# A change to a kernel

A Trainium2 kernel in raw Bass. Each change is traced through the code before it is run; then its result is given, and at the end why.

## The inputs

The reference program's inputs, by name, type and shape:

~~~text
x: float32 [16, 64, 256]
ctx_768: float32 [16, 1024, 192]
L0_xattn_Wq: float32 [256, 256]
L0_xattn_bq: float32 [256]
L0_xattn_Wk: float32 [256, 192]
L0_xattn_bk: float32 [256]
L0_xattn_Wv: float32 [256, 192]
L0_xattn_bv: float32 [256]
L0_attn_w_qkv: float32 [256, 768]
L0_attn_ln_w: float32 [256]
L0_attn_w_proj: float32 [256, 256]
L0_ffn_gate_w: float32 [8, 256]
L0_ffn_w1: float32 [8, 256, 704]
L0_ffn_w2: float32 [8, 704, 256]
L0_ffn_w3: float32 [8, 256, 704]
L0_ffn_sw1: float32 [256, 384]
L0_ffn_sw2: float32 [384, 256]
L0_ffn_sw3: float32 [256, 384]
L1_xattn_Wq: float32 [256, 256]
L1_xattn_bq: float32 [256]
L1_xattn_Wkv: float32 [512, 192]
L1_xattn_bkv: float32 [512]
L1_xattn_Wo: float32 [256, 256]
L1_xattn_bo: float32 [256]
L1_attn_attention_mask: int32 [4, 512]
L1_attn_ln_attn_g: float32 [256]
L1_attn_ln_attn_b: float32 [256]
L1_attn_Wq: float32 [256, 256]
L1_attn_bq: float32 [256]
L1_attn_Wk: float32 [256, 256]
L1_attn_bk: float32 [256]
L1_attn_Wv: float32 [256, 256]
L1_attn_bv: float32 [256]
L1_attn_ln_conv_g: float32 [256]
L1_attn_ln_conv_b: float32 [256]
L1_attn_conv_w: float32 [256, 64, 4]
L1_attn_conv_b: float32 [256]
L1_attn_ln_boom_g: float32 [256]
L1_attn_ln_boom_b: float32 [256]
L1_attn_Wb: float32 [1024, 256]
L1_attn_bb: float32 [1024]
L1_attn_Wu: float32 [256, 1024]
L1_attn_bu: float32 [256]
L1_ffn_router_W: float32 [256, 8]
L1_ffn_router_b: float32 [8]
L1_ffn_W1: float32 [8, 256, 1024]
L1_ffn_b1: float32 [8, 1024]
L1_ffn_W2: float32 [8, 1024, 256]
L1_ffn_b2: float32 [8, 256]
L2_xattn_Wq: float32 [256, 512]
L2_xattn_Wk: float32 [192, 512]
L2_xattn_Wv: float32 [192, 512]
L2_xattn_Wo: float32 [512, 256]
L2_xattn_bo: float32 [256]
L2_attn_theta_log: float32 [128]
L2_attn_nu_log: float32 [128]
L2_attn_gamma_log: float32 [128]
L2_attn_B_re: float32 [128, 256]
L2_attn_B_im: float32 [128, 256]
L2_attn_C_re: float32 [256, 128]
L2_attn_C_im: float32 [256, 128]
L2_attn_D: float32 [256]
L2_ffn_Wg: float32 [256, 8]
L2_ffn_bg: float32 [8]
L2_ffn_W1: float32 [8, 256, 1024]
L2_ffn_W2: float32 [8, 256, 1024]
L2_ffn_W3: float32 [8, 1024, 256]
L3_xattn_Wq: float32 [256, 512]
L3_xattn_Wk: float32 [192, 512]
L3_xattn_Wv: float32 [192, 512]
L3_xattn_Wo: float32 [512, 256]
L3_xattn_bo: float32 [256]
L3_attn_in_proj_w: float32 [256, 1024]
L3_attn_conv_w: float32 [512, 1, 3]
L3_attn_conv_b: float32 [512]
L3_attn_x_proj_w: float32 [512, 544]
L3_attn_dt_proj_w: float32 [512, 512]
L3_attn_dt_proj_b: float32 [512]
L3_attn_out_proj_w: float32 [512, 256]
L3_attn_A_log: float32 [512, 16]
L3_attn_D_param: float32 [512]
L3_ffn_k0: bool [512, 1024]
L3_ffn_k1: bool [1024, 1024]
L3_ffn_k2: bool [1024, 256]
L3_ffn_s0: float32 []
L3_ffn_s1: float32 []
L3_ffn_s2: float32 []
~~~

## The kernel

This version passes the check below. Parts that the changes do not touch are left out, as marked.

~~~python
import concourse.bass as bass
from concourse import mybir
from contextlib import ExitStack
F32 = mybir.dt.float32
BF16 = mybir.dt.bfloat16
U8 = mybir.dt.uint8
I32 = mybir.dt.int32
ALU = mybir.AluOpType
ACT = mybir.ActivationFunctionType
AX = mybir.AxisListType
P = 128
B, S, D = 16, 64, 256
T = B * S
NT = T // P
DC = D // P
# ... lines 16 to 18 left out
HALF = 512
class Chip:
    SEMS = 24
    def __init__(self, nc):
        self.nc = nc
        self.sets = [[nc.alloc_semaphore(f"stage_{s}_{n}") for n in range(self.SEMS)] for s in range(2)]
        self.stages = self.names = 0
        self.folded = nc.alloc_semaphore("residual_folded")
        self.abs_ready = nc.alloc_semaphore("abs_ready")
        self.rows_cleared = nc.alloc_semaphore("rows_cleared")
# ... lines 29 to 34 stand in the diff
        self.mine = list(chip.sets[chip.stages % 2])
        self.other = chip.sets[(chip.stages + 1) % 2]
        self.first = chip.stages == 0
        chip.stages += 1
        self.stack = ExitStack()
# ... lines 40 to 44 left out
    def sbuf(self, *shape, dtype=F32):
        self.chip.names = n = self.chip.names + 1
        return self.stack.enter_context(self.nc.sbuf_tensor(f"buf{n}", list(shape), dtype))
    def psum(self, *shape):
        self.chip.names = n = self.chip.names + 1
        return self.stack.enter_context(self.nc.psum_tensor(f"acc{n}", list(shape), F32))
    def sems(self, n):
        return [self.mine.pop() for _ in range(n)]
# ... lines 53 to 61 left out
def begin(chip, X, xn, xnT, ident, loads, sets=()):
    layer_norm(chip, X, xnT, ident, keep=xn, sets=sets, loads=loads)
class Chain:
    def __init__(self, eng, sem, base=0):
        self.eng, self.sem, self.base, self.n = eng, sem, base, 0
    def link(self, ins):
        self.n += 1
        ins.then_inc(self.sem, 1)
        self.eng.wait_ge(self.sem, self.base + self.n)
def layer_norm(chip, src, dstT, ident, eps=1e-5, keep=None, gain=None, sets=(), loads=()):
    nc = chip.nc
    with Stage(chip) as st:
# ... lines 74 to 77 left out
        xn = keep if keep is not None else st.sbuf(P, NT, D)
        turned = [[st.psum(P, HALF) for h in range(2)] for c in range(DC)]
# ... lines 80 to 82 left out
        block = st.block()
# ... lines 84 to 152 left out
def matmul_jobs(chip, jobs, loads, setup=None, nbanks=6, then=None):
    nc = chip.nc
    with Stage(chip) as st:
        banks = [st.psum(P, HALF) for _ in range(nbanks)]
        loaded, prepared, filled, act_done, dve_done, steps, act_steps, pool_steps = st.sems(8)
        done = {"act": act_done, "dve": dve_done, "steps": steps, "act_steps": act_steps, "pool_steps": pool_steps}
        then = then or {}
        turn, counts = [], {"act": 0, "dve": 0}
        for _, _, on, _ in jobs:
            counts[on] += 1
            turn.append(counts[on])
        block = st.block()
        @block.sync
        def _(sync):
            st.clear_other_set(sync)
            for dst, src in loads[0::2]:
                sync.dma_start(dst, src).then_inc(loaded, 16)
        @block.tensor
        def _(pe):
# ... lines 172 to 175 left out
            for n, (pairs, (r, w), on, write) in enumerate(jobs):
                if n >= nbanks:
                    before = jobs[n - nbanks][2]
# ... lines 179 to 212 left out
            def _(pool):
                then["pool"](pool, done)
def rows(r):
    return r if isinstance(r, slice) else slice(0, r)
def copy_out(dst):
    def write(eng, acc):
        return eng.copy(dst, acc) if is_scalar_engine(eng) else eng.tensor_copy(dst, acc)
    return write
def is_scalar_engine(eng):
    return eng.engine == mybir.EngineType.Activation
def halves(h):
    return slice(h * HALF, (h + 1) * HALF)
def lru(chip, X, xn, xnT, ident, w):
    nc = chip.nc
    HID = 128
    with ExitStack() as es:
        def sb(*shape):
            chip.names = n = chip.names + 1
            return es.enter_context(nc.sbuf_tensor(f"lru{n}", list(shape), F32))
# ... lines 232 to 248 left out
            def _(sync):
                st.clear_other_set(sync)
# ... lines 251 to 288 left out
        jobs = []
        for dst, wt in ((re[0], Bre), (im[0], Bim)):
            for h in range(2):
                def write(eng, acc, dst=dst, h=h):
                    return eng.activation(dst[:, halves(h)], acc, ACT.Copy, scale=g[:, 0:1])
# ... lines 294 to 299 left out
            def _(sync):
                st.clear_other_set(sync)
# ... lines 302 to 319 left out
        jobs = []
        for j in range(NT):
            def write(eng, acc, j=j):
                return eng.tensor_tensor(X[:, j, :], X[:, j, :], acc, ALU.add)
# ... lines 324 to 329 left out
        block = st.block()
        @block.vector
        def _(dve):
            for dst, value in sets:
                dve.memset(dst, value).then_inc(cleared, 1)
            dve.wait_ge(cleared, len(sets))
# ... lines 336 to 346 left out
        turned, written = st.sems(2)
        block = st.block()
        @block.sync
        def _(sync):
            st.clear_other_set(sync)
# ... lines 352 to 361 left out
        def _(dve):
            for j in range(NT):
                dve.wait_ge(turned, j + 1)
                write(dve, j, banks[j % 4][:, 0:D]).then_inc(written, 1)
def buffers(chip, es):
    def sb(*shape, dtype=F32):
        chip.names = n = chip.names + 1
        return es.enter_context(chip.nc.sbuf_tensor(f"buf{n}", list(shape), dtype))
    return sb
def tile(j):
    return slice(j * P, (j + 1) * P)
def binary_mlp(chip, X, xn, xnT, ident, w):
    F = 1024
    FC = F // P
    with ExitStack() as es:
        sb = buffers(chip, es)
        W0, W1, W2 = sb(P, DC, F), sb(P, FC, F), sb(P, FC, D)
# ... lines 379 to 390 left out
                def _(sync):
                    st.clear_other_set(sync)
                @block.scalar
                def _(act):
                    act.activation(W2[:, :, :], k2[:, :, :], ACT.Copy, scale=2.0, bias=-1.0)
                    act.activation(W1[:, 0:4, :], k1[:, 0:4, :], ACT.Copy, scale=2.0, bias=-1.0)
# ... lines 397 to 404 left out
            def write(eng, acc):
                if is_scalar_engine(eng):
                    return eng.activation(dst, acc, ACT.Relu, scale=sc[:, n:n + 1])
                return eng.tensor_scalar(dst, acc, sc[:, n:n + 1], 0.0, ALU.mult, ALU.max)
            return write
        jobs = []
        for n, (wt, src, kc, dst) in enumerate(((W0, xnT, DC, h1), (W1, h1, FC, h2))):
# ... lines 412 to 418 left out
            def write(eng, acc, j=j):
                return eng.scalar_tensor_tensor(out=X[:, j, :], in0=acc, scalar=sc[:, 2:3], in1=X[:, j, :],
                                                op0=ALU.mult, op1=ALU.add)
# ... lines 422 to 424 left out
    K, F = 4, 1024
# ... lines 426 to 428 left out
        sb = buffers(chip, es)
        H = sb(P, NT, D)
        aT = sb(P, DC, T)
        ones = sb(1, P)
# ... lines 433 to 452 left out
                    def write(eng, acc, c=c, h=h):
                        return eng.activation(convT[:, c, halves(h)], acc, ACT.Identity, bias=cb[:, c:c + 1])
# ... lines 455 to 459 left out
        layer_norm(chip, H, aT, ident, gain=(w["ln_attn_g"], w["ln_attn_b"]))
# ... lines 461 to 468 left out
                        def write(eng, acc, dst=dst, n=n, m=m, h=h):
                            b = bqkv[:, n, m:m + 1]
                            if is_scalar_engine(eng):
                                return eng.activation(dst[:, m, halves(h)], acc, ACT.Identity, bias=b)
                            return eng.tensor_scalar(dst[:, m, halves(h)], acc, b, None, ALU.add)
# ... lines 474 to 480 left out
                def _(sync):
                    st.clear_other_set(sync)
# ... lines 483 to 499 left out
        layer_norm(chip, H, aT, ident, gain=(w["ln_boom_g"], w["ln_boom_b"]))
        g = sb(P, FC, T)
        jobs = []
        for h in range(2):
            for m in range(FC):
                def write(eng, acc, m=m, h=h):
                    return eng.activation(g[:, m, halves(h)], acc, ACT.Gelu, bias=bb[:, m:m + 1])
                jobs.append(([(Wb[:, c, tile(m)], aT[:, c, halves(h)]) for c in range(DC)], (P, HALF), "act", write))
        matmul_jobs(chip, jobs, [])
        jobs = []
        for j in range(NT):
            def write(eng, acc, j=j):
                eng.tensor_tensor(X[:, j, :], X[:, j, :], H[:, j, :], ALU.add).then_inc(chip.folded, 1)
                eng.wait_ge(chip.folded, j + 1)
                return eng.tensor_tensor(X[:, j, :], X[:, j, :], acc, ALU.add)
# ... lines 515 to 517 left out
E = 8
def peeled(eng, n, first=1, last=0):
    yield from range(first)
    if n - last > first:
        with eng.Fori(first, n - last) as i:
            yield i
    yield from range(n - last, n)
def later(step, least):
    return step >= least if isinstance(step, int) else True
# ... lines 527 to 529 left out
        sb = buffers(chip, es)
# ... lines 531 to 533 left out
        ones = sb(1, P)
        begin(chip, X, xn, xnT, ident, loads + [(lower[:, :], w["lower"].partition_broadcast(P))],
              [(ones[:, :], 1.0)])
        jobs = []
        for j in range(NT):
            def write(eng, acc, j=j):
                return eng.tensor_copy(logits[:, j, :], acc)
# ... lines 541 to 549 left out
            def _(sync):
                st.clear_other_set(sync)
            @block.scalar
            def _(act):
                act.wait_ge(shifted, 1)
                act.activation(ex[:, :, :], ex[:, :, :], ACT.Exp).then_inc(exp_done, 1)
# ... lines 556 to 580 left out
TILES = 26
def routing_tables(sb, w):
    tables = {"tri": sb(P, P), "lower": sb(P, E * E), "tile_rows": sb(P, TILES), "tile_no": sb(P, TILES)}
    return tables, [(t[:, :], w[n] if n == "tri" else w[n].partition_broadcast(P)) for n, t in tables.items()]
def routed_experts(chip, X, xn, xnT, ident, choice, chosen, K, tables, width, gated, loads_of, shared=None):
    nc = chip.nc
    bias = not gated
    M = -(-width // P)
    last = width - (M - 1) * P
    UP = 2 if gated else 1
    RING = 4
    with ExitStack() as es:
        sb = buffers(chip, es)
        pos, picked = sb(P, NT, E), sb(P, NT, E)
        before = sb(P, NT + 1, E)
        count, tiles, base, grid = sb(P, E), sb(P, E), sb(P, E), sb(P, TILES * E)
        tri, lower, tile_rows, tile_no = (tables[n] for n in ("tri", "lower", "tile_rows", "tile_no"))
        ones, tile_expert = sb(P, P), sb(P, TILES)
        expert_int, rounds_int = sb(1, TILES, dtype=I32), sb(1, 1, dtype=I32)
        row, scale = sb(P, K, NT), sb(P, K, NT)
# ... lines 601 to 606 left out
        flat = "p j e -> p (j e)"
        jobs = [([(ones[:, :], before[:, NT, :])], (P, E), "dve", copy_out(count[:, :])),
                ([(tri[:, :], chosen[:, :, :].rearrange(flat)), (ones[:, :], before[:, 0:NT, :].rearrange(flat))],
                 (P, NT * E), "dve", copy_out(pos[:, :, :].rearrange(flat)))]
        matmul_jobs(chip, jobs, [], setup=prefixes)
# ... lines 612 to 615 left out
            def _(sync):
                st.clear_other_set(sync)
# ... lines 618 to 652 left out
        with Stage(chip) as st:
# ... lines 654 to 671 left out
            if shared:
                s1, s3, s2, hid_s = shared
                MS = s2.shape[1]
# ... lines 675 to 702 left out
                def tokens(n, x):
                    wait_past(sync, turned, n - 1)
                    sync.dma_start(rows_in[x][:, :], chip.sent[bass.ds(n, 1)].rearrange("o p d -> (o p) d")
                                   ).then_inc(row_in[x], 16)
# ... lines 707 to 776 left out
            def _(act):
                def take_out(n, x):
                    act.wait_ge(turned, n + 1)
                    wait_past(act, up_filled, (n - 1) * M)
                    act.copy(taken[x][:, :, :], acc_turn[:, :, :]).then_inc(taken_ready, 1)
# ... lines 782 to 817 left out
            def _(dve):
# ... lines 819 to 864 left out
                for j in range(NT):
                    if j % 2 == 0:
                        dve.wait_ge(gathered[j // 2], got + 32 * K)
                    for k in range(K):
                        if k:
                            dve.wait_ge(weighed, (3 if K == 2 else 1) + j + 1)
                        dve.scalar_tensor_tensor(out=X[:, j, :], in0=back[:, j, k, :], scalar=scale[:, k, j:j + 1],
                                                 in1=X[:, j, :], op0=ALU.mult, op1=ALU.add
                                                 ).then_inc(weighed if k == 0 else hid_ready, 1)
def shared_and_routed(chip, X, xn, xnT, ident, w):
    HID, SH = 704, 384
    with ExitStack() as es:
        sb = buffers(chip, es)
        choice, chosen, gate = sb(P, NT, E), sb(P, NT, E), sb(P, DC, E)
        MS = SH // P
# ... lines 880 to 892 left out
        routed_experts(chip, X, xn, xnT, ident, choice, chosen, 2, tables, HID, True, loads_of, (s1, s3, s2, hid_s))
def top1_experts(chip, X, xn, xnT, ident, w):
    with ExitStack() as es:
        sb = buffers(chip, es)
        choice, chosen, gate, gb = sb(P, NT, E), sb(P, NT, E), sb(P, DC, E), sb(1, E)
        tables, table_loads = routing_tables(sb, w)
        route(chip, X, xn, xnT, ident, gate, gb, 1, "all", w, choice, chosen,
              [(gate[:, :, :], w["router_W"]), (gb[:, :], w["router_b"])] + table_loads)
        def loads_of(x, e, Wup, Wdn, b_up, b_dn):
            one = bass.ds(e, 1)
            return ([(Wup[x][0][:, :, :], w["W1"][one].rearrange("o p k n -> p (o k) n"))],
                    [(b_up[x][:, :], w["b1"][one].rearrange("o p m -> p (o m)")),
                     (Wdn[x][:, :, :], w["W2"][one].rearrange("o p k n -> p (o k) n")),
# ... lines 906 to 1065 stand in the diff
    R = HT * S
    N = heads // HT
    BL = 2 if N > 1 else 4
    U = BL * N
    PAIR = 2 * N
    ROUNDS, G = B // BL, B * N
    K1 = q1.shape[0]
    NB = 2 if N > 1 else 4
    with Stage(chip) as st:
# ... lines 1075 to 1086 left out
        acc_m0, acc_m1, acc_y = acc_my[:, 0:R], acc_my[0:C1, R:2 * R], acc_my[:, D:2 * D]
        ctx_in = st.sems(NB)
        (ones_ready, staged, scores_ready, max_ready, probs_ready, probs_turned, turned_copied, mixed_filled,
         inverse_ready, mixed_ready, mixed_turned, mixed_copied, y_filled, added) = st.sems(14)
        block = st.block()
# ... lines 1092 to 1181 left out
        def _(act):
            def body(i, u, g):
# ... lines 1184 to 1191 left out
                if live(g, 3):
                    v = (u - 3) % U
                    h0, at = v % N * HT, (v // N) % 2 * S
# ... lines 1195 to 1203 left out
        def _(dve):
# ... lines 1205 to 1207 left out
            def body(i, u, g):
# ... lines 1209 to 1217 left out
                if live(g, 4) and (u - 4) % PAIR == PAIR - 1:
                    p = i * (U // PAIR) + (u - 3 - PAIR) // PAIR
                    at = bass.ds(p, 1)
# ... lines 1221 to 1236 left out
        sb = buffers(chip, es)
        qT, q0, q1 = sb(P, DC, T), sb(P, 1, T), sb(C1 + 1, 1, T)
        Wq, Wk, bq = sb(P, DC, D), sb(P, DC, CC + 1), sb(P, DC)
        out0, out1, bv, ones = sb(P, 1, D), sb(C1, 1, D), sb(1, D), sb(1, P)
# ... lines 1241 to 1243 left out
        jobs = []
        for m in range(DC):
            for h in range(2):
                def write(eng, acc, m=m, h=h):
                    return eng.tensor_scalar(qT[:, m, halves(h)], acc, bq[:, m:m + 1], D ** -0.5, ALU.add, ALU.mult)
                jobs.append(([(Wq[:, k, tile(m)], xnT[:, k, halves(h)]) for k in range(DC)], (P, HALF), "dve", write))
        matmul_jobs(chip, jobs, [])
        jobs = []
# ... lines 1252 to 1272 left out
        acc_y = st.psum(P, HALF)
# ... lines 1274 to 1276 left out
        block = st.block()
# ... lines 1278 to 1292 left out
        def _(pool):
            pool.tensor_tensor(X[:, :, :], X[:, :, :], bias[:, :].unsqueeze(1).broadcast_to([P, NT, D]), ALU.add
                               ).then_inc(biased, 1)
# ... lines 1296 to 1399 left out
            def add(g):
                if g == 0:
                    dve.wait_ge(biased, 1)
                dve.wait_ge(y_filled, g + 1)
                dve.tensor_tensor(X[:, g, :], X[:, g, :], acc_y[:, 0:L], ALU.add).then_inc(added, 1)
# ... lines 1405 to 1416 left out
def eight_head_xattn(chip, X, xn, xnT, ident, w):
    HEADS, DH = 8, 64
# ... lines 1419 to 1421 left out
        sb = buffers(chip, es)
# ... lines 1423 to 1434 left out
                    def write(eng, acc, m=m, h=h):
                        dst = qT[:, m, halves(h)]
                        if is_scalar_engine(eng):
                            return eng.activation(dst, acc, ACT.Copy, scale=DH ** -0.5)
                        return eng.tensor_scalar(dst, acc, DH ** -0.5, None, ALU.mult)
# ... lines 1440 to 1448 left out
                            def write(eng, acc, qd=qd, n=2 * i + e, h=h):
                                dst = qd[:, 8 * h:8 * h + 8, n, :]
                                src = acc.rearrange("p (b s) -> p b s", s=S)
                                return eng.copy(dst, src) if is_scalar_engine(eng) else eng.tensor_copy(dst, src)
# ... lines 1453 to 1471 left out
    RING = 8
    K1 = C1 + 1
    with ExitStack() as es:
        sb = buffers(chip, es)
# ... lines 1476 to 1483 left out
        jobs = []
# ... lines 1485 to 1679 left out
                def add(g):
                    if g == 0:
                        dve.wait_ge(biased, 1)
                    dve.wait_ge(y_filled, g + 1)
                    dve.tensor_tensor(X[:, g, :], X[:, g, :], acc_y, ALU.add).then_inc(added, 1)
# ... lines 1685 to 1703 left out
def selective_scan(chip, X, xn, xnT, ident, w):
    nc = chip.nc
    CH, NS = 512, 16
    C = CH // P
    with ExitStack() as es:
        sb = buffers(chip, es)
# ... lines 1710 to 1712 left out
        early = es.enter_context(ExitStack())
# ... lines 1714 to 1726 left out
                    def write(eng, acc, m=m, h=h):
                        if m < C:
                            return eng.tensor_copy(up[:, m, 8 * h:8 * h + 8, 1:S + 1],
                                                   acc.rearrange("p (b s) -> p b s", s=S))
                        return eng.activation(gate[:, m - C, halves(h)], acc, ACT.Silu)
# ... lines 1732 to 1803 left out
        with Stage(chip) as st:
# ... lines 1805 to 1878 left out
            def _(pe):
                for i, x, s, c, n in rounds(pe):
                    pe.wait_ge(out_ready, n + 1)
                    first = isinstance(s, int) and s == 0
                    last = isinstance(s, int) and s == NS - 1
# ... lines 1884 to 1886 left out
        jobs = []
        for j in range(NT):
            def write(eng, acc, j=j):
                return eng.tensor_tensor(X[:, j, :], X[:, j, :], acc, ALU.add)
            jobs.append(([(u[:, k, tile(j)], Wo[:, k, :]) for k in range(C)], (P, D), "dve", write))
        matmul_jobs(chip, jobs, [])
def turn_to_features(chip, pairs, ident):
    with Stage(chip) as st:
        banks = [st.psum(P, HALF) for _ in range(6)]
        turned, act_done, dve_done = st.sems(3)
        block = st.block()
        units = [(src, dst, c, h) for src, dst in pairs for c in range(DC) for h in range(2)]
        @block.sync
        def _(sync):
            st.clear_other_set(sync)
# ... lines 1902 to 1910 left out
        def _(act):
            for n, (src, dst, c, h) in enumerate(units):
                if n % 2 == 0:
                    act.wait_ge(turned, n + 1)
                    act.copy(dst[:, c, halves(h)], banks[n % 6][:, :]).then_inc(act_done, 1)
        @block.vector
        def _(dve):
            for n, (src, dst, c, h) in enumerate(units):
                if n % 2 == 1:
                    dve.wait_ge(turned, n + 1)
                    dve.tensor_copy(dst[:, c, halves(h)], banks[n % 6][:, :]).then_inc(dve_done, 1)
def local_attention(chip, X, xn, xnT, ident, w):
    nc = chip.nc
    DH = 16
    N = D // DH // 2
    BL = 2
    ROUNDS = B // BL
    with ExitStack() as es:
        sb = buffers(chip, es)
# ... lines 1930 to 1932 left out
        with ExitStack() as inner:
# ... lines 1934 to 1965 left out
            def root(act, done):
                act.wait_ge(done["steps"], 6)
                act.activation(std[:, :, :], ms[:, :, :], ACT.Sqrt).then_inc(done["act_steps"], 1)
            matmul_jobs(chip, jobs, [], then={"dve": normalise, "act": root})
            turn_to_features(chip, ((qk[0], qT), (qk[1], kT)), ident)
        with Stage(chip) as st:
# ... lines 1972 to 1977 left out
            scale, scaled = st.sbuf(P, D), st.sbuf(P, D)
# ... lines 1979 to 1981 left out
            acc_o, acc_y = st.psum(P, HALF), st.psum(P, HALF)
            acc_mixed, acc_scale = acc_o[:, 0:D], acc_o[:, D:2 * D]
            (always, staged, scored, shifted, exp_done, turned, turned_copied, mixed_filled, mixed_ready,
             values_ready, spread_ready, scale_ready, scaled_ready, y_filled, added, score_steps, norm_steps
             ) = st.sems(17)
            block = st.block()
            def steps(eng, body):
                for i in peeled(eng, ROUNDS, 3):
# ... lines 1990 to 1994 left out
                return lag <= g < B + lag if isinstance(g, int) else True
            @block.sync
            def _(sync):
                st.clear_other_set(sync)
                for scratch in (chip.sent_rows, chip.done_rows):
# ... lines 2000 to 2005 stand in the diff
                    if live(g, 0):
                        if later(g, 2):
                            pool.wait_ge(scored, g - 1)
                        for c in range(DC):
                            for s in range(2):
                                q = N // DC
                                pool.tensor_tensor(
                                    a[x][:, c * q:(c + 1) * q, s, :],
                                    qT[:, c:c + 1, bass.ds(g * S, S)].broadcast_to([P, q, S]),
                                    pairs_mask[:, :, s:s + 1].broadcast_to([P, q, S]), ALU.mult).then_inc(staged, 1)
                    if live(g, 1):
                        if later(g, 3):
                            pool.wait_ge(mixed_filled, g - 2)
                        pool.tensor_copy(values[(x + 1) % 2][:, :], v[:, bass.ds(g - 1, 1), :].rearrange(
# ... lines 2020 to 2079 left out
            def _(dve):
                dve.memset(total[0][:, :], 0.0).then_inc(always, 1)
                def body(i, x, g):
# ... lines 2083 to 2106 left out
                    if live(g, 2):
                        y = x % 2
                        dve.wait_ge(mixed_filled, g - 1)
                        dve.tensor_copy(scale[:, :], acc_scale).then_inc(scale_ready, 1)
                        dve.wait_ge(scale_ready, g - 1)
                        dve.tensor_tensor(scaled[:, :], acc_mixed, scale[:, :], ALU.mult).then_inc(scaled_ready, 1)
                        dve.wait_ge(scaled_ready, g - 1)
                        if y == 0 and later(g, 4):
                            dve.wait_ge(y_filled, i - 1)
# ... lines 2116 to 2118 left out
                        if y == 1:
                            at = bass.ds(i - 1, 1)
                            dve.wait_ge(y_filled, i)
                            dve.tensor_tensor(X[:, at, :].rearrange("p o d -> p (o d)"),
                                              X[:, at, :].rearrange("p o d -> p (o d)"), acc_y[:, 0:D], ALU.add
                                              ).then_inc(added, 1)
                steps(dve, body)
def program(nc, w, out, stages):
    chip = Chip(nc)
    with ExitStack() as es:
        X = es.enter_context(nc.sbuf_tensor("x_tokens", [P, NT, D], F32))
        xn = es.enter_context(nc.sbuf_tensor("xn_tokens", [P, NT, D], F32))
        xnT = es.enter_context(nc.sbuf_tensor("xn_features", [P, DC, T], F32))
        ident = es.enter_context(nc.sbuf_tensor("identity", [P, P], F32))
# ... lines 2133 to 2138 stand in the diff
            block = st.block()
            @block.vector
            def _(dve):
                dve.memset(zeros[:, :], 0.0).then_inc(zeroed, 1)
            @block.sync
            def _(sync):
                st.clear_other_set(sync)
                sync.dma_start(X[:, :, :], w["x"]).then_inc(loaded, 16)
                sync.dma_start(ident[:, :], w["identity"]).then_inc(loaded, 16)
                sync.wait_ge(zeroed, 1)
                sync.wait_ge(loaded, 32)
# ... lines 2150 to 2152 left out
        for s in stages:
            LAYERS[s](chip, X, xn, xnT, ident, sub(s + "_"))
        with Stage(chip) as st:
            stored = nc.alloc_semaphore("x_stored")
            block = st.block()
            @block.sync
            def _(sync):
                st.clear_other_set(sync)
                sync.dma_start(out, X[:, :, :]).then_inc(stored, 16)
                sync.wait_ge(stored, 16)
LAYERS = {"L0_attn": local_attention, "L3_attn": selective_scan, "L1_xattn": sixteen_head_xattn, "L0_xattn": one_head_xattn, "L2_xattn": eight_head_xattn, "L3_xattn": eight_head_xattn, "L0_ffn": shared_and_routed, "L1_ffn": top1_experts, "L2_ffn": capacity_experts, "L2_attn": lru, "L3_ffn": binary_mlp, "L1_attn": conv_pool_mlp}
STAGES = ["L0_xattn", "L0_attn", "L0_ffn", "L1_xattn", "L1_attn", "L1_ffn", "L2_xattn", "L2_attn", "L2_ffn", "L3_xattn", "L3_attn", "L3_ffn"]
def layouts(inputs):
# ... lines 2166 to 2231 left out
    def per_expert(m):
        return m.reshape(E, -1, P, m.shape[-1]).transpose(0, 2, 1, 3)
# ... lines 2234 to 2237 left out
    whole = a[p + "w2"].shape[1] // P * P
# ... lines 2239 to 2243 left out
    o[p + "W1"], o[p + "W2"] = per_expert(a[p + "W1"]), per_expert(a[p + "W2"])
    o[p + "b1"] = a[p + "b1"].reshape(E, -1, P).transpose(0, 2, 1)
    o[p + "b2"] = a[p + "b2"]
    p = "L2_ffn_"
    o[p + "Wg"], o[p + "bg"] = kpn(a[p + "Wg"]), a[p + "bg"].reshape(1, E)
# ... lines 2249 to 2255 stand in the diff
        o[q + "tile_no"] = np.arange(TILES, dtype=np.float32)
    return o
def kernel(**inputs):
    import numpy as np
    import concourse.bacc as bacc
# ... lines 2261 to 2263 left out
    for name, a in layouts(inputs).items():
        a = np.ascontiguousarray(a)
        arrays[f"in_{name}"] = a
        w[name] = nc.dram_tensor(f"in_{name}", a.shape, mybir.dt.from_np(a.dtype), kind="ExternalInput").ap()
    out = nc.dram_tensor("out_0", (P, NT, D), F32, kind="ExternalOutput").ap()
    program(nc, w, out, STAGES)
    r = run(nc, [arrays], core_ids=[0])
    got = np.asarray(r.results[0]["out_0"])
    return got.transpose(1, 0, 2).reshape(B, S, D)
~~~

## The check

Each version is built for the chip and then run in the instruction-level simulator with its race detector on. The run must end, and the outputs must be finite and agree with the reference within bounds. A version can fail by a data race, a semaphore race, a deadlock, NaN or inf, wrong values, a read of memory that it has not written, or a refusal by the build. The simulator fills memory that was never written with NaN and refuses most reads of bytes that still belong to an earlier tile.

## Change 1, to the kernel above

~~~diff
--- before.py
+++ after.py
@@ -29,6 +29,9 @@
         self.scattered = nc.alloc_semaphore("rows_scattered")
         self.gathered = [nc.alloc_semaphore(f"rows_gathered_{n}") for n in range(4)]
         self.moved = 0
+        self.slots_cleared = nc.alloc_semaphore("slots_cleared")
+        self.slots_scattered = nc.alloc_semaphore("slots_scattered")
+        self.slots_gathered = [nc.alloc_semaphore(f"slots_gathered_{n}") for n in range(4)]
 class Stage:
     def __init__(self, chip):
         self.chip, self.nc = chip, chip.nc
@@ -906,160 +909,235 @@
                      (b_dn[x][:, :], w["b2"][one].rearrange("o d -> (o d)").partition_broadcast(P))])
         routed_experts(chip, X, xn, xnT, ident, choice, chosen, 1, tables, 1024, False, loads_of)
 def capacity_experts(chip, X, xn, xnT, ident, w):
+    nc = chip.nc
     HID = 1024
     M = HID // P
     CAP = int(T / E * 1.25)
     HC = CAP // 2
+    SLOTS = E * CAP
+    K = 2
+    RING = 4
     with ExitStack() as es:
         sb = buffers(chip, es)
         choice, chosen, gate, gb = sb(P, NT, E), sb(P, NT, E), sb(P, DC, E), sb(1, E)
-        slot, before = sb(P, NT, E), sb(P, NT, E)
-        tri, ones, iota = sb(P, P), sb(P, P), sb(P, CAP)
+        slot, before, spill = sb(P, NT, E), sb(P, NT, E), sb(P, NT, E)
+        tri, ones, firsts = sb(P, P), sb(P, P), sb(P, 3 * E)
+        row, scale = sb(P, K, NT), sb(P, K, NT)
+        to_int, from_int = sb(P, K, NT, dtype=I32), sb(P, K, NT, dtype=I32)
         route(chip, X, xn, xnT, ident, gate, gb, 2, "chosen", w, choice, chosen,
               [(gate[:, :, :], w["Wg"]), (gb[:, :], w["bg"]), (tri[:, :], w["tri"]),
-               (iota[:, :], w["iota"].partition_broadcast(P))])
+               (firsts[:, :], w["firsts"].partition_broadcast(P))])
         def prefixes(dve, chain):
             dve.memset(ones[:, :], 1.0)
             chain.link(dve.memset(before[:, 0, :], 0.0))
             for j in range(1, NT):
                 chain.link(dve.tensor_tensor(before[:, j, :], before[:, j - 1, :], chosen[:, j - 1, :], ALU.add))
         flat = "p j e -> p (j e)"
-        def write(eng, acc):
-            return eng.tensor_tensor(slot[:, :, :].rearrange(flat), acc, chosen[:, :, :].rearrange(flat), ALU.mult)
+        def places(dve, done):
+            c = Chain(dve, done["pool_steps"])
+            c.link(dve.engine_nop())
+            dve.wait_ge(done["dve"], 1)
+            full = [P, NT, E]
+            c.link(dve.tensor_scalar(spill[:, :, :], slot[:, :, :], CAP + 0.5, None, ALU.is_gt))
+            c.link(dve.tensor_tensor(spill[:, :, :], spill[:, :, :],
+                                     firsts[:, E:2 * E].unsqueeze(1).broadcast_to(full), ALU.mult))
+            c.link(dve.tensor_tensor(slot[:, :, :], slot[:, :, :], spill[:, :, :], ALU.add))
+            c.link(dve.tensor_tensor(slot[:, :, :], slot[:, :, :],
+                                     firsts[:, 0:E].unsqueeze(1).broadcast_to(full), ALU.add))
+            c.link(dve.tensor_tensor(slot[:, :, :], slot[:, :, :], chosen[:, :, :], ALU.mult))
+            c.link(dve.tensor_tensor(spill[:, :, :], chosen[:, :, :],
+                                     firsts[:, 2 * E:3 * E].unsqueeze(1).broadcast_to(full), ALU.mult))
+            c.link(dve.tensor_reduce(row[:, 0, :], spill[:, :, :], AX.X, ALU.max))
+            c.link(dve.tensor_tensor(spill[:, :, :], spill[:, :, :], row[:, 0, :].unsqueeze(2).broadcast_to(full),
+                                     ALU.is_equal))
+            c.link(dve.tensor_tensor(before[:, :, :], spill[:, :, :], slot[:, :, :], ALU.mult))
+            c.link(dve.tensor_reduce(row[:, 0, :], before[:, :, :], AX.X, ALU.add))
+            c.link(dve.tensor_reduce(row[:, 1, :], slot[:, :, :], AX.X, ALU.add))
+            c.link(dve.tensor_tensor(row[:, 1, :], row[:, 1, :], row[:, 0, :], ALU.subtract))
+            c.link(dve.tensor_scalar(row[:, :, :], row[:, :, :], -1.0, None, ALU.add))
+            c.link(dve.tensor_copy(to_int[:, :, :], row[:, :, :]))
+            c.link(dve.tensor_scalar(row[:, 0, :], row[:, 0, :], float(SLOTS), None, ALU.min))
+            c.link(dve.tensor_scalar(row[:, 1, :], row[:, 1, :], float(SLOTS - CAP), None, ALU.min))
+            dve.tensor_copy(from_int[:, :, :], row[:, :, :])
         jobs = [([(tri[:, :], chosen[:, :, :].rearrange(flat)), (ones[:, :], before[:, :, :].rearrange(flat))],
-                 (P, NT * E), "dve", write)]
-        matmul_jobs(chip, jobs, [], setup=prefixes)
+                 (P, NT * E), "dve", copy_out(slot[:, :, :].rearrange(flat)))]
+        matmul_jobs(chip, jobs, [], setup=prefixes, then={"dve": places})
         with Stage(chip) as st:
             W1, W2 = ([st.sbuf(P, DC, HID) for _ in range(2)] for _ in range(2))
             W3 = [st.sbuf(P, M, D) for _ in range(2)]
-            cur, scale = ([st.sbuf(P, NT) for _ in range(2)] for _ in range(2))
-            hot = [st.sbuf(P, NT, CAP) for _ in range(2)]
-            hotT = st.sbuf(HC, 2, T)
-            taken = st.sbuf(P, DC, CAP)
-            sil, hid = st.sbuf(P, M, CAP), st.sbuf(P, M, CAP)
-            given = st.sbuf(HC, 2, D)
-            acc_take, acc_out = st.psum(P, DC, HALF // 2), st.psum(HC, 2, D)
-            acc_turn = [st.psum(P, HALF) for _ in range(2)]
-            acc_up = [st.psum(P, 2, HALF // 2) for _ in range(2)]
-            acc_y = [st.psum(P, HALF) for _ in range(2)]
-            weights_in = st.sems(2)
-            (cols_ready, cur_steps, hot_ready, take_filled, taken_ready, turned, turn_copied, up_filled, silu_done,
-             hid_ready, out_filled, given_ready, y_filled, added) = st.sems(14)
+            rows_in = [st.sbuf(HC, 2, D) for _ in range(2)]
+            taken = [st.sbuf(P, DC, CAP) for _ in range(2)]
+            sil, hid = st.sbuf(P, RING, CAP), st.sbuf(P, M, CAP)
+            out = st.sbuf(P, DC, CAP)
+            given = [st.sbuf(HC, 2, D) for _ in range(2)]
+            back = st.sbuf(P, NT, K, D)
+            acc_up = [st.psum(P, 2, HALF // 2) for _ in range(RING)]
+            acc_down = st.psum(P, DC, HALF // 2)
+            acc_turn = st.psum(P, DC, HALF // 2)
+            acc_back = st.psum(HC, 2, D)
+            up_in, down_in, row_in, written, written_early = (st.sems(2) for _ in range(5))
+            scattered, gathered = chip.slots_scattered, chip.slots_gathered
+            (turned, taken_ready, up_filled, silu_done, hid_ready, down_filled, out_ready, turned_back, given_ready,
+             weighed, added) = st.sems(11)
+            sent = chip.slots_sent[0:SLOTS].rearrange("(e s p) d -> e p s d", s=2, p=HC)
+            done = chip.slots_done[0:SLOTS].rearrange("(e s p) d -> e p s d", s=2, p=HC)
+            early = chip.slots_early[0:SLOTS - CAP].rearrange("(e s p) d -> e p s d", s=2, p=HC)
             block = st.block()
             @block.sync
             def _(sync):
                 st.clear_other_set(sync)
-                for i in peeled(sync, E // 2):
+                def weights(e):
+                    x = e % 2
+                    if e >= 2:
+                        sync.wait_ge(up_filled, (e - 1) * M)
+                    for dst, name in ((W1, "W1"), (W2, "W2")):
+                        sync.dma_start(dst[x][:, :, :], w[name][e]).then_inc(up_in[x], 16)
+                    if e >= 2:
+                        sync.wait_ge(down_filled, e - 1)
+                    sync.dma_start(W3[x][:, :, :], w["W3"][e]).then_inc(down_in[x], 16)
+                def tokens(e):
+                    if e >= 2:
+                        sync.wait_ge(turned, e - 1)
+                    sync.dma_start(rows_in[e % 2][:, :, :], sent[e]).then_inc(row_in[e % 2], 16)
+                for e in range(2):
+                    weights(e)
+                sync.wait_ge(scattered, 16 * K * NT)
+                for e in range(2):
+                    tokens(e)
+                for e in range(2, E):
+                    weights(e)
+                    tokens(e)
+            @block.gpsimd
+            def _(pool):
+                pool.wait_ge(chip.slots_cleared, 48)
+                for j in range(NT):
+                    for k in range(K):
+                        pool.indirect_dma_start(chip.slots_sent, bass.IndirectOffsetOnAxis(to_int[:, k, j:j + 1], axis=0),
+                                                xn[:, j, :], None).then_inc(scattered, 16)
+                for k in (1, 0):
                     for x in range(2):
-                        e = i * 2 + x
-                        if later(i, 1):
-                            sync.wait_ge(out_filled, e - 1)
-                        for dst, name in ((W1, "W1"), (W2, "W2"), (W3, "W3")):
-                            sync.dma_start(dst[x][:, :, :], w[name][bass.ds(e, 1)].rearrange("o p k n -> p (o k) n")
-                                           ).then_inc(weights_in[x], 16)
+                        if k:
+                            pool.wait_ge(written_early[x], (E - x) // 2 * 16)
+                        else:
+                            pool.wait_ge(written[x], E // 2 * 16)
+                    for j in range(NT):
+                        pool.indirect_dma_start(back[:, j, k, :], None, (chip.slots_done, chip.slots_early)[k],
+                                                bass.IndirectOffsetOnAxis(from_int[:, k, j:j + 1], axis=0)
+                                                ).then_inc(gathered[k * 2 + j // 4], 16)
             @block.tensor
             def _(pe):
-                for i in peeled(pe, E // 2):
-                    for x in range(2):
-                        e = i * 2 + x
-                        pe.wait_ge(hot_ready, e + 1)
-                        if later(e, 1):
-                            pe.wait_ge(taken_ready, e)
+                def take(e):
+                    x = e % 2
+                    pe.wait_ge(row_in[x], e // 2 * 16 + 16)
+                    if e:
+                        pe.wait_ge(taken_ready, e)
+                    for c in range(DC):
+                        for s in range(2):
+                            ins = pe.transpose(acc_turn[:, c, s * HC:(s + 1) * HC], rows_in[x][:, s, tile(c)],
+                                               ident[0:HC, 0:HC])
+                    ins.then_inc(turned, 1)
+                def give(e):
+                    pe.wait_ge(out_ready, e + 1)
+                    if e:
+                        pe.wait_ge(given_ready, e)
+                    for s in range(2):
                         for c in range(DC):
-                            for j in range(NT):
-                                ins = pe.matmul(acc_take[:, c, 0:CAP], xn[:, j, tile(c)], hot[x][:, j, :],
-                                                start=(j == 0), stop=(j == NT - 1))
-                        ins.then_inc(take_filled, 1)
-                        for n in range(4):
-                            if later(e * 4 + n, 2):
-                                pe.wait_ge(turn_copied, e * 4 + n - 1)
-                            for q in range(4):
-                                s, j = n // 2, (n % 2) * 4 + q
-                                ins = pe.transpose(acc_turn[n % 2][0:HC, q * P:(q + 1) * P],
-                                                   hot[x][:, j, s * HC:(s + 1) * HC], ident[:, :])
-                            ins.then_inc(turned, 1)
-                        pe.wait_ge(weights_in[x], i * 48 + 48)
-                        pe.wait_ge(taken_ready, e + 1)
-                        for m in range(M):
-                            if later(e * M + m, 2):
-                                pe.wait_ge(hid_ready, e * M + m - 1)
-                            for u, wt in enumerate((W1[x], W2[x])):
-                                for k in range(DC):
-                                    ins = pe.matmul(acc_up[m % 2][:, u, 0:CAP], wt[:, k, tile(m)], taken[:, k, :],
-                                                    start=(k == 0), stop=(k == DC - 1))
-                            ins.then_inc(up_filled, 1)
-                        pe.wait_ge(hid_ready, e * M + M)
-                        if later(e, 1):
-                            pe.wait_ge(given_ready, e)
-                        for s in range(2):
-                            for k in range(M):
-                                ins = pe.matmul(acc_out[:, s, :], hid[:, k, s * HC:(s + 1) * HC], W3[x][:, k, :],
-                                                start=(k == 0), stop=(k == M - 1))
-                        ins.then_inc(out_filled, 1)
-                        pe.wait_ge(given_ready, e + 1)
-                        pe.wait_ge(turn_copied, e * 4 + 4)
-                        for j in range(NT):
-                            if later(e * NT + j, 2):
-                                pe.wait_ge(added, e * NT + j - 1)
-                            for s in range(2):
-                                ins = pe.matmul(acc_y[j % 2][:, 0:D], hotT[:, s, tile(j)], given[:, s, :],
-                                                start=(s == 0), stop=(s == 1))
-                            ins.then_inc(y_filled, 1)
+                            ins = pe.transpose(acc_back[:, s, tile(c)], out[:, c, s * HC:(s + 1) * HC], ident[:, :])
+                    ins.then_inc(turned_back, 1)
+                take(0)
+                for e in range(E):
+                    x = e % 2
+                    pe.wait_ge(up_in[x], e // 2 * 32 + 32)
+                    pe.wait_ge(taken_ready, e + 1)
+                    for m in range(M):
+                        n = e * M + m
+                        if n >= RING:
+                            pe.wait_ge(hid_ready, n - RING + 1)
+                        for u, wt in enumerate((W1[x], W2[x])):
+                            for k in range(DC):
+                                ins = pe.matmul(acc_up[n % RING][:, u, 0:CAP], wt[:, k, tile(m)], taken[x][:, k, :],
+                                                start=(k == 0), stop=(k == DC - 1))
+                        ins.then_inc(up_filled, 1)
+                        if e and m == 1:
+                            give(e - 1)
+                    if e + 1 < E:
+                        take(e + 1)
+                    pe.wait_ge(down_in[x], e // 2 * 16 + 16)
+                    if e:
+                        pe.wait_ge(out_ready, e)
+                    for c in range(DC):
+                        for k in range(M):
+                            if c == 0:
+                                pe.wait_ge(hid_ready, e * M + k + 1)
+                            ins = pe.matmul(acc_down[:, c, 0:CAP], W3[x][:, k, tile(c)], hid[:, k, :],
+                                            start=(k == 0), stop=(k == M - 1))
+                    ins.then_inc(down_filled, 1)
+                give(E - 1)
             @block.scalar
             def _(act):
-                for i in peeled(act, E // 2):
-                    for x in range(2):
-                        e = i * 2 + x
-                        act.wait_ge(take_filled, e + 1)
-                        if later(e, 1):
-                            act.wait_ge(up_filled, e * M)
-                        act.copy(taken[:, :, :], acc_take[:, :, 0:CAP]).then_inc(taken_ready, 1)
-                        for n in range(4):
-                            act.wait_ge(turned, e * 4 + n + 1)
-                            if n == 0 and later(e, 1):
-                                act.wait_ge(y_filled, e * NT)
-                            act.copy(hotT[:, n // 2, halves(n % 2)], acc_turn[n % 2][0:HC, :]).then_inc(turn_copied, 1)
-                        for m in range(M):
-                            act.wait_ge(up_filled, e * M + m + 1)
-                            if m == 0 and later(e, 1):
-                                act.wait_ge(hid_ready, e * M)
-                            act.activation(sil[:, m, :], acc_up[m % 2][:, 0, 0:CAP], ACT.Silu).then_inc(silu_done, 1)
-                        act.wait_ge(out_filled, e + 1)
-                        if later(e, 1):
-                            act.wait_ge(y_filled, e * NT)
-                        act.copy(given[:, :, :], acc_out[:, :, :]).then_inc(given_ready, 1)
+                def take_out(e):
+                    act.wait_ge(turned, e + 1)
+                    if e >= 2:
+                        act.wait_ge(up_filled, (e - 1) * M)
+                    act.copy(taken[e % 2][:, :, :], acc_turn[:, :, 0:CAP]).then_inc(taken_ready, 1)
+                def put_out(e):
+                    act.wait_ge(given_ready, e + 1)
+                    act.dma_start(done[e], given[e % 2][:, :, :]).then_inc(written[e % 2], 16)
+                    if e < E - 1:
+                        act.dma_start(early[e], given[e % 2][:, :, :]).then_inc(written_early[e % 2], 16)
+                take_out(0)
+                for e in range(E):
+                    for m in range(M):
+                        n = e * M + m
+                        act.wait_ge(up_filled, n + 1)
+                        if n >= RING:
+                            act.wait_ge(hid_ready, n - RING + 1)
+                        act.activation(sil[:, n % RING, :], acc_up[n % RING][:, 0, 0:CAP], ACT.Silu).then_inc(silu_done, 1)
+                        if e and m == 4:
+                            put_out(e - 1)
+                    if e + 1 < E:
+                        take_out(e + 1)
+                    act.wait_ge(down_filled, e + 1)
+                    if e:
+                        act.wait_ge(turned_back, e)
+                    act.copy(out[:, :, :], acc_down[:, :, 0:CAP]).then_inc(out_ready, 1)
+                put_out(E - 1)
             @block.vector
             def _(dve):
-                def one_hot(e, x):
-                    at = bass.ds(e, 1)
-                    if later(e, 2):
-                        dve.wait_ge(added, e * NT - NT)
-                    dve.tensor_copy(cur[x][:, :], slot[:, :, at].rearrange("p j o -> p (j o)"))
-                    dve.tensor_copy(scale[x][:, :], choice[:, :, at].rearrange("p j o -> p (j o)")
-                                    ).then_inc(cols_ready, 1)
-                    dve.wait_ge(cols_ready, e + 1)
-                    if later(e, 2):
-                        dve.wait_ge(turned, e * 4 - 4)
+                def give_out(e):
+                    dve.wait_ge(turned_back, e + 1)
+                    if e >= 2:
+                        dve.wait_ge(written[e % 2], e // 2 * 16)
+                        dve.wait_ge(written_early[e % 2], e // 2 * 16)
+                    dve.tensor_copy(given[e % 2][:, :, :], acc_back[:, :, :]).then_inc(given_ready, 1)
+                def add(k):
                     for j in range(NT):
-                        ins = dve.tensor_scalar(hot[x][:, j, :], iota[:, :], cur[x][:, j:j + 1], None, ALU.is_equal)
-                    ins.then_inc(hot_ready, 1)
-                for i in peeled(dve, E // 2):
-                    for x in range(2):
-                        e = i * 2 + x
-                        one_hot(e, x)
-                        for m in range(M):
-                            dve.wait_ge(silu_done, e * M + m + 1)
-                            if m == 0 and later(e, 1):
-                                dve.wait_ge(out_filled, e)
-                            dve.tensor_tensor(hid[:, m, :], sil[:, m, :], acc_up[m % 2][:, 1, 0:CAP],
-                                              ALU.mult).then_inc(hid_ready, 1)
-                        if later(e, 1):
-                            dve.wait_ge(added, e * NT)
-                        for j in range(NT):
-                            dve.wait_ge(y_filled, e * NT + j + 1)
-                            dve.scalar_tensor_tensor(out=X[:, j, :], in0=acc_y[j % 2][:, 0:D],
-                                                     scalar=scale[x][:, j:j + 1], in1=X[:, j, :],
-                                                     op0=ALU.mult, op1=ALU.add).then_inc(added, 1)
+                        if j % 4 == 0:
+                            dve.wait_ge(gathered[k * 2 + j // 4], 64)
+                        if k == 0:
+                            dve.wait_ge(added, j + 1)
+                        dve.scalar_tensor_tensor(out=X[:, j, :], in0=back[:, j, k, :], scalar=scale[:, k, j:j + 1],
+                                                 in1=X[:, j, :], op0=ALU.mult, op1=ALU.add).then_inc(added, 1)
+                dve.tensor_tensor(spill[:, :, :], spill[:, :, :], choice[:, :, :], ALU.mult).then_inc(weighed, 1)
+                dve.wait_ge(weighed, 1)
+                dve.tensor_reduce(scale[:, 0, :], spill[:, :, :], AX.X, ALU.add)
+                dve.tensor_tensor(before[:, :, :], choice[:, :, :], spill[:, :, :], ALU.subtract).then_inc(weighed, 1)
+                dve.wait_ge(weighed, 2)
+                dve.tensor_reduce(scale[:, 1, :], before[:, :, :], AX.X, ALU.add).then_inc(weighed, 1)
+                dve.wait_ge(weighed, 3)
+                for e in range(E):
+                    if e:
+                        dve.wait_ge(down_filled, e)
+                    for m in range(M):
+                        n = e * M + m
+                        dve.wait_ge(silu_done, n + 1)
+                        dve.tensor_tensor(hid[:, m, :], sil[:, n % RING, :], acc_up[n % RING][:, 1, 0:CAP], ALU.mult
+                                          ).then_inc(hid_ready, 1)
+                        if e and m == 3:
+                            give_out(e - 1)
+                give_out(E - 1)
+                for k in (1, 0):
+                    add(k)
 def attend_context(chip, X, q0, q1, out0, out1, out_bias, ones, w, heads, ident):
     nc = chip.nc
     HT = min(heads, 2)
@@ -2000,6 +2078,13 @@
                     sync.dma_start(scratch.rearrange("(n p) d -> p n d", p=P),
                                    chip.zeros[:, :].unsqueeze(1).broadcast_to([P, TILES, D])
                                    ).then_inc(chip.rows_cleared, 16)
+                slots = chip.slots_done.shape[0] - 1
+                sync.dma_start(chip.slots_sent[0:slots].rearrange("(n p) d -> p n d", p=P),
+                               chip.zeros[:, :].unsqueeze(1).broadcast_to([P, slots // P, D])
+                               ).then_inc(chip.slots_cleared, 16)
+                for scratch in (chip.slots_done, chip.slots_early):
+                    last = scratch.shape[0] - 1
+                    sync.dma_start(scratch[last:last + 1], chip.zeros[0:1, :]).then_inc(chip.slots_cleared, 16)
             @block.gpsimd
             def _(pool):
                 def body(i, x, g):
@@ -2133,6 +2218,10 @@
         zeros = chip.zeros = es.enter_context(nc.sbuf_tensor("zeros", [P, D], F32))
         chip.sent_rows = nc.dram_tensor("rows_sent", [TILES * P, D], F32, kind="Internal").ap()
         chip.done_rows = nc.dram_tensor("rows_done", [TILES * P, D], F32, kind="Internal").ap()
+        slots = E * int(T / E * 1.25)
+        chip.slots_sent = nc.dram_tensor("slots_sent", [slots + E * T, D], F32, kind="Internal").ap()
+        chip.slots_done = nc.dram_tensor("slots_done", [slots + 1, D], F32, kind="Internal").ap()
+        chip.slots_early = nc.dram_tensor("slots_early", [slots - slots // E + 1, D], F32, kind="Internal").ap()
         chip.sent, chip.done = (r.rearrange("(n p) d -> n p d", p=P) for r in (chip.sent_rows, chip.done_rows))
         with Stage(chip) as st:
             loaded, zeroed = st.sems(2)
@@ -2249,7 +2338,8 @@
     for n in ("W1", "W2", "W3"):
         o[p + n] = per_expert(a[p + n])
     o[p + "tri"] = np.triu(np.ones((P, P), np.float32))
-    o[p + "iota"] = np.arange(1, int(T / E * 1.25) + 1, dtype=np.float32)
+    cap, e = int(T / E * 1.25), np.arange(E, dtype=np.float32)
+    o[p + "firsts"] = np.concatenate([cap * e, E * cap + (T - cap) * e, e + 1])
     for q in ("L0_ffn_", "L1_ffn_"):
         o[q + "tri"] = o[p + "tri"]
         o[q + "tile_rows"] = P * np.arange(TILES, dtype=np.float32)
~~~

### Trace

1. Hunks in order.
 - `Chip` gains `slots_cleared`, `slots_scattered` and four `slots_gathered`, outside the stage sets.
 - `capacity_experts`: the one-hot selection becomes row indices (`to_int`, `from_int`), computed in `places`, then scatter, expert loop, gather and add. New SBUF buffers in the expert-loop stage are `rows_in`, `taken[2]`, a `sil` ring of 4, `out`, `given[2]` and `back`. PSUM holds four `acc_up`, `acc_down`, `acc_turn`, `acc_back`. 21 stage semaphores are taken.
 - `local_attention`: three clearing DMAs on `slots_cleared`.
 - `program`: DRAM `slots_sent`, `slots_done`, `slots_early`.
 - `layouts`: `iota` is replaced by `firsts`.

2. Constants. T=1024, E=8, CAP=160, HC=80, SLOTS=1280, M=8, NT=8. `slots_sent` has 1280+8192=9472 rows, `slots_done` 1281, `slots_early` 1280-160+1=1121. `firsts` has 24 values, matching `sb(P, 3 * E)`, and stays float32.

3. Do the indices stay in bounds? After the job, `slot` is the 1-based rank s. With s ≤ 160, `spill` is 0 and the row is s+160e-1, at most 1279. With s ≥ 161, the sum is s+(1280+864e)+160e-1 = 1280+1024e+s-1. For e=7, s=1024 that is 9471, the last row. All integers are far below 2^24, so fp32 is exact. Two tokens never share (e, s), so no index repeats inside one scatter, which the Trainium skill's DMA page demands.

4. Which expert goes to k=0? `spill = chosen * (e+1)`, then max and `is_equal`, give a one-hot at the higher chosen expert. `row[:,1]` is the sum minus `row[:,0]`, the lower one, so e ≤ 6 and an in-capacity row is at most 1119. Overflows clamp to 1280 and 1120, the last rows of `slots_done` and `slots_early`, which the clearing DMAs set to zero. A dropped token therefore adds zero, as the all-zero one-hot row did.

5. `places` ordering: each in-place step is linked by `Chain` on `pool_steps`, and `dve.wait_ge(done["dve"], 1)` covers the one job's copy. `to_int` is copied and linked before `row` is clamped. The last `tensor_copy(from_int...)` has no increment, and the Pool reads it in the next stage. The printed `act.activation(W1[:, 0:4, :]...)` also ends without an increment, but the code between stages is left out. The dispatch of `then["dve"]` is left out too, and so is any use of `engine_nop` elsewhere.

6. Scales. `spill` still holds the one-hot; `scale[:,0]` is the choice there and `scale[:,1]` the sum of `choice - spill`. This needs `choice` to be zero for unchosen experts. The old code did not need it, since its one-hot was zero. The body of `route` is left out; its "chosen" argument fits masked weights but does not prove them. The three steps are joined by `weighed` 1, 2 and 3; wait 3 comes after all scale writes on this in-order engine.

7. Clearing. `slots` = 1280, and 1280/128 = 10 copies of `zeros`. Three DMAs give 48, equal to `pool.wait_ge(chip.slots_cleared, 48)`. `zeros` is set in the first stage, and L0_attn precedes L2_ffn. Unfilled slots in the first 1280 rows read as zero; rows above are never read.

8. Scatter: 16 DMAs × 16 = 256 = `16 * K * NT`. Sync waits for the full count before `tokens(0)`. The destinations are disjoint, so the lack of order among scatters does not matter.

9. Loads. `weights(2)` waits `up_filled` 8 and `down_filled` 1; `tokens(2)` waits `turned` 1. At e=7: `up_filled` 48 (expert 5 done), `down_filled` 6, `turned` 6. PE waits at e=7: `up_in[1]` 128 from 4×2 DMAs, `down_in[1]` 64, `row_in[1]` 64. Can two generations mix on one semaphore? No: each new load is issued only after PE consumed the previous one in that slot.

10. First trips. PE: `take(0)`, eight ups, `take(1)` (`taken_ready` 1), down(0). ACT: `take_out(0)`, eight silus, `take_out(1)`, the `out` copy on `down_filled` 1. At e=1 PE does m=0,1, then `give(0)` on `out_ready` 1, already reachable. DVE at m=3 waits `turned_back` 1; ACT at m=4 waits `given_ready` 1. Does that knot? ACT's silu m=4 needs PE m=4, which needs `hid_ready` 9, produced by DVE m=0 before `give_out`. No cycle. PE's `take(2)` needs `tokens(2)`, free once down(0) is done.

11. Middle and last trips. At e=4, `take(5)` waits `taken_ready` 5, made before up(4). Sync's `weights(5)` needs `up_filled` 32 and `down_filled` 4, both past. After e=7, `give(7)` waits `out_ready` 8 and `given_ready` 7, `give_out(7)` waits `turned_back` 8, and `put_out(7)` waits `given_ready` 8. All arrive.

12. Reuse of buffers.
 - `acc_up` and `sil`: both writers wait `hid_ready` n-3, so item n-4 has been read; DVE reads its `acc_up` half only after `silu_done`, so ACT and DVE do not meet in that bank.
 - `hid`: DVE waits `down_filled` e.
 - `taken[x]`: ACT waits `up_filled` (e-1)*8.
 - `acc_turn`: `taken_ready` e. `acc_down`: `out_ready` e. `out`: `turned_back` e. `acc_back`: `given_ready` e.
 - Each PSUM tensor fills at most 2 KiB, seven banks of eight. The two groups in `acc_down` run one after the other, so the second `start` clears bits of a finished sum only, by the Trainium skill's PSUM rules.

13. `given[x]` against its two DMAs: at e=7 DVE waits `written[1]` 48 and `written_early[1]` 48, from experts 1, 3, 5. Both hold. At e=6, `written_early[0]` 48 comes from 0, 2, 4. Expert 7 skips the early store, and no later reuse counts on it.

14. Shapes: `sent[e]` is [80, 2, 256]. The transposes give [128,80] into column s*80, with `ident[0:HC, 0:HC]`. Down gives [128 features, 160 slots], and the back transpose returns [80,128] blocks. Slot order e*160+s*80+p is the same both ways.

15. Gathers. k=1 waits `written_early` 64 and 48, which `(E - x) // 2 * 16` gives. k=0 waits `written` 64 for both x. Could the k=1 gather race `put_out(7)`? That store touches `slots_done` only, while the gather reads `slots_early`. Each `gathered` entry gets 4×16=64, awaited in full. For k=0, `added` j+1 proves the k=1 addition of the same `X[:, j, :]`.

16. Semaphores: 10+11=21 of 24 in the set. SBUF growth is small beside 224 KiB: about 84 KiB for the stage.

17. Weighing. No printed line shows a fault. The riskiest new access is the k=0 gather of `slots_done`, closed by `pool.wait_ge(written[x], E // 2 * 16)` with the k=1 gather kept to `slots_early`. What remains open is whether `choice` is masked (wrong values if not) and whether the builder takes `engine_nop`. The forecast is a pass.

Verdict before the run: it passes the check (chance of passing: 84 in 100).

### Result

The version passed the check. It also gave the right result on a Trainium2 chip.

## Why change 1 passed

A near version failed with a data race:

~~~text
RaceCondition: Single-core race (core 0)
WRITE(slots_done) without proper synchronization with prior op READ(slots_done) that updates slots_gathered_2 to 48, but this WRITE only waited on slots_gathered_2 >= 0. Both are SDMA packets (numbered per (queue, engine) ring, over the whole run, in the order their producers registered them): prior is packet #66 on SWDGE queue 0 (qPoolDynamic) engine 8; current is packets on HWDGE queue of Activation (qActDynamicHW) engines 0,1,2,3,4,5,6,7,8,9,10,11,12,13,14,15 (#73 on engine 0): different DMA queues, and nothing but a waited semaphore orders packets across queues. Remedy: wait the earlier DM [cut]
[cut]
~~~

From that version to this one (the hunks that bear on the fault; 5 others are left out):

~~~diff
--- before.py
+++ after.py
@@ -946,12 +946,17 @@
                                      firsts[:, 0:E].unsqueeze(1).broadcast_to(full), ALU.add))
             c.link(dve.tensor_tensor(slot[:, :, :], slot[:, :, :], chosen[:, :, :], ALU.mult))
-            c.link(dve.tensor_reduce(row[:, 0, :], slot[:, :, :], AX.X, ALU.max))
+            c.link(dve.tensor_tensor(spill[:, :, :], chosen[:, :, :],
+                                     firsts[:, 2 * E:3 * E].unsqueeze(1).broadcast_to(full), ALU.mult))
+            c.link(dve.tensor_reduce(row[:, 0, :], spill[:, :, :], AX.X, ALU.max))
+            c.link(dve.tensor_tensor(spill[:, :, :], spill[:, :, :], row[:, 0, :].unsqueeze(2).broadcast_to(full),
+                                     ALU.is_equal))
+            c.link(dve.tensor_tensor(before[:, :, :], spill[:, :, :], slot[:, :, :], ALU.mult))
+            c.link(dve.tensor_reduce(row[:, 0, :], before[:, :, :], AX.X, ALU.add))
             c.link(dve.tensor_reduce(row[:, 1, :], slot[:, :, :], AX.X, ALU.add))
             c.link(dve.tensor_tensor(row[:, 1, :], row[:, 1, :], row[:, 0, :], ALU.subtract))
-            c.link(dve.tensor_tensor(spill[:, :, :], slot[:, :, :], row[:, 0, :].unsqueeze(2).broadcast_to(full),
-                                     ALU.is_equal))
             c.link(dve.tensor_scalar(row[:, :, :], row[:, :, :], -1.0, None, ALU.add))
-            dve.tensor_copy(to_int[:, :, :], row[:, :, :])
-            c.link(dve.tensor_scalar(row[:, :, :], row[:, :, :], float(SLOTS), None, ALU.min))
+            c.link(dve.tensor_copy(to_int[:, :, :], row[:, :, :]))
+            c.link(dve.tensor_scalar(row[:, 0, :], row[:, 0, :], float(SLOTS), None, ALU.min))
+            c.link(dve.tensor_scalar(row[:, 1, :], row[:, 1, :], float(SLOTS - CAP), None, ALU.min))
             dve.tensor_copy(from_int[:, :, :], row[:, :, :])
         jobs = [([(tri[:, :], chosen[:, :, :].rearrange(flat)), (ones[:, :], before[:, :, :].rearrange(flat))],
@@ -977,4 +982,5 @@
             sent = chip.slots_sent[0:SLOTS].rearrange("(e s p) d -> e p s d", s=2, p=HC)
             done = chip.slots_done[0:SLOTS].rearrange("(e s p) d -> e p s d", s=2, p=HC)
+            early = chip.slots_early[0:SLOTS - CAP].rearrange("(e s p) d -> e p s d", s=2, p=HC)
             block = st.block()
             @block.sync
@@ -1010,9 +1016,11 @@
                                                 xn[:, j, :], None).then_inc(scattered, 16)
                 for k in (1, 0):
-                    experts = E - k
                     for x in range(2):
-                        pool.wait_ge(written[x], (experts + 1 - x) // 2 * 16)
+                        if k:
+                            pool.wait_ge(written_early[x], (E - x) // 2 * 16)
+                        else:
+                            pool.wait_ge(written[x], E // 2 * 16)
                     for j in range(NT):
-                        pool.indirect_dma_start(back[:, j, k, :], None, chip.slots_done,
+                        pool.indirect_dma_start(back[:, j, k, :], None, (chip.slots_done, chip.slots_early)[k],
                                                 bass.IndirectOffsetOnAxis(from_int[:, k, j:j + 1], axis=0)
                                                 ).then_inc(gathered[k * 2 + j // 4], 16)
@@ -1076,4 +1084,6 @@
                     act.wait_ge(given_ready, e + 1)
                     act.dma_start(done[e], given[e % 2][:, :, :]).then_inc(written[e % 2], 16)
+                    if e < E - 1:
+                        act.dma_start(early[e], given[e % 2][:, :, :]).then_inc(written_early[e % 2], 16)
                 take_out(0)
                 for e in range(E):
@@ -2210,4 +2222,5 @@
         chip.slots_sent = nc.dram_tensor("slots_sent", [slots + E * T, D], F32, kind="Internal").ap()
         chip.slots_done = nc.dram_tensor("slots_done", [slots + 1, D], F32, kind="Internal").ap()
+        chip.slots_early = nc.dram_tensor("slots_early", [slots - slots // E + 1, D], F32, kind="Internal").ap()
         chip.sent, chip.done = (r.rearrange("(n p) d -> n p d", p=P) for r in (chip.sent_rows, chip.done_rows))
         with Stage(chip) as st:
~~~

The weak place is overlapping the k=1 gathers with expert 7's store. The Pool must start those gathers once experts 0 to 6 are stored, while `put_out(7)` may still be running.

In the near version both touched `slots_done`. With `experts = E - k` = 7, the waits were `written[0]` 64 and `written[1]` 48, so the store of expert 7 was not covered. The message names a Pool-queue READ that brings `slots_gathered_2` to 48, which is a k=1 gather, and an Activation-queue WRITE that waited on it only for 0. That write is `done[7]`: the Activation queue writes `slots_done` only in `put_out`, and the stores of experts 0 to 6 were awaited before the gather.

The row choice was also unsafe there. `row[:, 0, :]` was the maximum of `slot`, so an overflowed lower expert could take it and leave an expert 7 row to k=1.

Now `(chip.slots_done, chip.slots_early)[k]` sends k=1 to another tensor, and `if e < E - 1` keeps expert 7 out of it. The early waits are 64 and 48, covering seven stores. `firsts[:, 2 * E:3 * E]` picks by expert number, so k=1 is always expert 0 to 6, rows up to 1119, or the zero row 1120. The k=0 gathers wait for 64 on both `written`.

The deciding rule is in the message and the Trainium skill's DMA page: only a waited semaphore orders DMAs across queues.

The trace in hindsight. Step 15 decided it: it asked whether the k=1 gather could race `put_out(7)` and closed that on the separate tensor, with early waits of 64 and 48 that recount correctly. Step 4 supplies the other half, that k=1 never needs an expert 7 row. Steps 5 and 6 rested on left-out lines: the code between stages, the handling of `then["dve"]`, and the body of `route`. The pass settles for the checker that the build takes `engine_nop`, that the unmarked `from_int` copy raises no race, and that the values agree with `choice` as `route` leaves it. The separate chip run gave the right result as well.

To carry over. When gathers from a DRAM scratch are started before its last store, check that the rows they pick belong to the stores already awaited even when an entry overflows its capacity.
